# Gated memory read, expert self-attention, cross-attention and expert MLP layers

A Trainium2 kernel in raw Bass, and a series of changes to it. Each change is traced through the code, then its result is given.

The kernel handles four batch rows as two turns of two rows each. The sync engine loads `X`, `mem` and the mask for a turn, moves split operands through DRAM scratch and stores the result, while the tensor, scalar, vector and gpsimd engines each walk the same `stages()` list and run the handlers they own. Tensor engine results go into eight PSUM banks, which the scalar and vector engines empty; `claim` makes a bank wait for its earlier reader within a turn. Order between engines comes from semaphores: a `Signal` has a count per turn, and `waiter` waits for `it * signal.per + n`. `pair_done` counts setup and finished turns, and `out_stored` counts the stores of a turn.

## The inputs

The reference program's inputs, by name, type and shape:

~~~text
x: float32 [4, 256, 256]
ctx_1024: float32 [4, 256, 128]
pos_1xS: int32 [1, 256]
mask_BxS_ik0: int32 [4, 256]
L0_xattn_W_mem: float32 [256, 128]
L0_xattn_W_gate: float32 [256, 512]
L0_xattn_b_gate: float32 [256]
L0_xattn_norm_w: float32 [256]
L1_xattn_ln_in_w: float32 [256]
L1_xattn_ln_post_attn_w: float32 [256]
L1_xattn_ln_post_cross_w: float32 [256]
L1_xattn_v_qkv: float32 [256, 768]
L1_xattn_l_qkv: float32 [256, 768]
L1_xattn_v_dense: float32 [256, 256]
L1_xattn_l_dense: float32 [256, 256]
L1_xattn_cq_w: float32 [256, 128]
L1_xattn_ckv_w: float32 [128, 256]
L1_xattn_cdense_w: float32 [128, 256]
L1_xattn_v_gate: float32 [256, 688]
L1_xattn_v_up: float32 [256, 688]
L1_xattn_v_down: float32 [688, 256]
L1_xattn_l_gate: float32 [256, 688]
L1_xattn_l_up: float32 [256, 688]
L1_xattn_l_down: float32 [688, 256]
~~~

## The kernel

This version passes the check below. Parts that the changes do not touch are left out, as marked.

~~~python
from contextlib import ExitStack
import numpy as np
import concourse.bass as bass
from concourse import mybir
F32 = mybir.dt.float32
BF16 = mybir.dt.bfloat16
I32 = mybir.dt.int32
ALU = mybir.AluOpType
ACT = mybir.ActivationFunctionType
AX_X = mybir.AxisListType.X
P = 128
BATCH, S, D = 4, 256, 256
C = 128
NH = 16
HD = D // NH
CHD = C // NH
FF = 688
FF2 = 2 * FF
NF = -(-FF2 // P)
EPS = 1e-6
PAIR = 2 * S
NT = PAIR // P
DC = D // P
RING = 8
VW = 32
NEG = -1e30
SELF_Q = (0, 0, 0, 1, 1, 2)
SELF_K = (0, 1, 2, 0, 1, 0)
CROSS_Q = (0, 0, 0, 1, 1, 1, 2, 2, 2)
CROSS_K = (0, 1, 2, 0, 1, 2, 0, 1, 2)
SELF_ROWS = len(SELF_Q) * HD
CROSS_ROWS = len(CROSS_Q) * CHD
C_ID, C_MQ, C_MK, C_T, C_MIX, C_TAB = 0, P, 2 * P, 3 * P, 3 * P + 2, 3 * P + 4
C_END = C_TAB + 2 * 2 * HD
# ... lines 35 to 52 left out
def build(nc, t):
# ... lines 54 to 57 left out
    with ExitStack() as stack:
        def sb(name, shape, dt=F32):
            return stack.enter_context(nc.sbuf_tensor(name, shape, dt))
# ... lines 61 to 80 left out
        X = sb("X", [P, NT, D])
        mem = sb("mem", [P, NT, C])
        UT = sb("UT", [P, 2, DC, S])
# ... lines 84 to 87 left out
        TV = sb("TV", [P, 2, DC, S])
        TL = sb("TL", [P, 2, DC, S])
        QR = sb("QR", [P, NT, 2 * D])
# ... lines 91 to 94 left out
        H = shared[:, 0:2 * NF * PAIR].bitcast(F32).rearrange("p (i s) -> p i s", i=NF)
# ... lines 96 to 99 left out
        V = sb("V", [P, NT, NH, VW])
# ... lines 101 to 114 left out
        bank = [stack.enter_context(nc.psum_tensor(f"bank{j}", [P, 512], F32)) for j in range(8)]
        self_d = nc.dram_tensor("self_parts", [2, 2, 3, D, S], BF16, kind="Internal").ap()
        cross_d = nc.dram_tensor("cross_parts", [2, 2, 3, C, S], BF16, kind="Internal").ap()
        class Signal:
            def __init__(self, name, per=0):
                self.sem = stack.enter_context(nc.semaphore(name))
                self.per = per
# ... lines 122 to 127 left out
        prep_psum, prep_ready = Signal("prep_psum"), Signal("prep_ready")
        pair_done = Signal("pair_done", 1)
        x_loaded, mem_loaded = Signal("x_loaded", 16), Signal("mem_loaded", 16)
        mask_loaded, out_stored = Signal("mask_loaded", 16), Signal("out_stored", 16 * NT)
# ... lines 132 to 165 left out
        masks_ready = Signal("masks_ready", 1)
        v_step = Signal("v_step", V_STEPS)
        def waiter(eng, it):
            seen = {}
            def wait(signal, n):
                if seen.get(signal, 0) < n:
                    seen[signal] = n
                    eng.wait_ge(signal.sem, it * signal.per + n)
            return wait
# ... lines 175 to 187 left out
                yield ("attend", 0, 0, hg)
            after = [("unhead", 0, 0), ("ctxT", 0), ("dense", 0), ("norm", 2, 0)]
            for hg in range(4):
                yield ("attend", 0, 1, hg)
                yield after[hg]
            yield from (("uT", 0, 0), ("cq", 0), ("unhead", 0, 1), ("ctxT", 1), ("stack_cross", 0), ("dense", 1),
                        ("norm", 2, 1), ("uT", 0, 1), ("cq", 1), ("stack_cross", 1))
            for u in range(16):
                yield ("scores", 1, 0, u)
            for u in range(16):
                yield ("scores", 1, 1, u)
                if u == 3:
                    yield ("rows", 1, 0)
            yield ("rows", 1, 1)
            for hg in range(4):
                yield ("attend", 1, 0, hg)
            after = [("unhead", 1, 0), ("cdense", 0), ("norm", 3, 0), ("uT", 1, 0)]
            for hg in range(4):
                yield ("attend", 1, 1, hg)
                yield after[hg]
            yield from (("unhead", 1, 1), ("cdense", 1), ("norm", 3, 1), ("uT", 1, 1))
            yield from (("hidden", i) for i in range(NF))
            yield from (("down", n) for n in range(NT))
        def run(handlers):
            for name, *args in stages():
                if name in handlers:
                    handlers[name](*args)
        def split_no(kind, g=0):
            return {"ck": 0, "q": 1 + 2 * g, "k": 2 + 2 * g, "cq": 5 + g}[kind]
        def score_no(layer, g, u):
            return (24 + 16 * g if layer else 12 * g) + u
        NU = (3, 4)
        def exp_no(layer, g, hg, u):
            return (24 if layer else 0) + NU[layer] * (4 * g + hg) + u
        def head_no(layer, g, hg):
            return 8 * layer + 4 * g + hg
        block = stack.enter_context(nc.Block())
        @block.sync
        def _(sp):
            sp.dma_start(const[:], t["const"]).then_inc(c_loaded.sem, 16)
            sp.dma_start(w_mem[:], t["L0_xattn_W_mem"].rearrange("(c p) e -> p c e", p=P)).then_inc(gate_loaded.sem, 16)
            sp.dma_start(H[:, 0:DC, :],
                         t["L0_xattn_W_gate"].rearrange("(c p) f -> p c f", p=P)).then_inc(gate_loaded.sem, 16)
            def turn(it):
                wait = waiter(sp, it)
                if it > 0:
                    sp.wait_ge(pair_done.sem, it + 1)
                    sp.wait_ge(out_stored.sem, it * out_stored.per)
                sp.dma_start(X[:], x_d[it]).then_inc(x_loaded.sem, 16)
                sp.dma_start(mem[:], ctx_d[it]).then_inc(mem_loaded.sem, 16)
                sp.dma_start(maski[:].rearrange("p b s -> p (b s)"), mask_d[it].partition_broadcast(P)).then_inc(mask_loaded.sem, 16)
                def write(no, g, kind, src, width):
                    wait(parts_ready, no + 1)
                    for c in range(width // P):
                        dst = (self_d if width == D else cross_d)[kind, g][:, P * c:P * c + P, :]
                        sp.dma_start(dst.rearrange("p d t -> d p t"), src(c)).then_inc(scratch_w[no].sem, 16)
                def read(no, g, kind, dst, order, hd, width, signal):
                    n = 16 * (width // P) * (2 if no == 0 else 1)
                    sp.wait_ge(scratch_w[no].sem, it * n + n)
                    src = (self_d if width == D else cross_d)[kind, g]
                    for r, p in enumerate(order):
                        sp.dma_start(dst[hd * r:hd * r + hd], src[p].rearrange("(h d) t -> d h t", d=hd))\
                            .then_inc(signal.sem, 16)
                def split(kind, g):
                    no = split_no("qk"[kind], g)
                    write(no, g, kind, lambda c: parts[:, kind, c, :, S * g:S * g + S], D)
                def stack_self_(g):
                    for kind, dst, order in ((0, Qs[g], SELF_Q), (1, Ks[g], SELF_K)):
                        read(split_no("qk"[kind], g), g, kind, dst, order, HD, D, stack_self[g])
                def rows(layer, g):
                    wait(nm_ready, 2 * layer + g + 1)
                    top = (SELF_ROWS, CROSS_ROWS)[layer]
                    for j in range(2):
                        sp.dma_start(Qs[g][top + j:top + j + 1, :, :], nm_parts[:, g, j:j + 1, :])\
                            .then_inc(max_rows[g].sem, 16)
                def ckv():
                    for g in range(2):
                        write(0, g, 1, lambda c: ck_parts[:, :, S * g:S * g + S], C)
                def stack_cross_(g):
                    write(split_no("cq", g), g, 0, lambda c: cq_parts[:, :, S * g:S * g + S], C)
                    wait(st_psum, exp_no(0, g, 3, 2) + 1)
                    sp.dma_start(Ks[g][CROSS_ROWS:CROSS_ROWS + 2], Ks[g][SELF_ROWS:SELF_ROWS + 2])\
                        .then_inc(stack_cross[g].sem, 16)
                    read(0, g, 1, Ks[g], CROSS_K, CHD, C, stack_cross[g])
                    read(split_no("cq", g), g, 0, Qs[g], CROSS_Q, CHD, C, stack_cross[g])
                def down(n):
                    wait(out_ready, n + 1)
                    sp.dma_start(out_d[it][:, n, :], X[:, n, :]).then_inc(out_stored.sem, 16)
                run({"ckv": ckv, "split": split, "stack_self": stack_self_, "rows": rows,
                     "stack_cross": stack_cross_, "down": down})
            for it in range(2):
                turn(it)
            sp.wait_ge(out_stored.sem, 2 * out_stored.per)
        @block.gpsimd
        def _(pool):
            pool.memset(half[:, 0:2], -0.5).then_inc(consts_ready.sem, 1)
            pool.memset(half[:, 2:4], EPS).then_inc(consts_ready.sem, 1)
            def turn(it):
                wait = waiter(pool, it)
                def norm(k, g):
                    no, cols = 2 * k + g, slice(4 * k + 2 * g, 4 * k + 2 * g + 2)
                    wait(sumsq_ready, 2 * no + 2)
                    pool.tensor_tensor(var[:, cols], sumsq[:, cols], half[:, 2:4], ALU.add)\
                        .then_inc(var_ready.sem, 1)
                    wait(var_ready, no + 1)
                    pool.tensor_tensor(rstd[:, cols], var[:, cols], half[:, 0:2], ALU.pow).then_inc(rstd_ready.sem, 1)
                def fuse():
                    for k in range(2):
                        for g in range(2):
                            norm(k, g)
                def hidden(i):
                    wait(masks_ready, 1)
                    wait(silu_ready, i + 1)
                    if i >= 2:
                        wait(h_ready, i - 1)
                    rows = min(P, FF2 - P * i)
                    m = vm if P * i + rows <= FF else (lm if P * i >= FF else mixm)
                    pool.tensor_tensor(probs[0:rows, 2 + i % 2, :], probs[0:rows, i % 2, :],
                                       m[0:rows].rearrange("p b s -> p (b s)"), ALU.mult)\
                        .then_inc(silu_masked.sem, 1)
                run({"fuse": fuse, "norm": norm, "hidden": hidden})
            pool.wait_ge(consts_ready.sem, N_CONSTS)
            for it in range(2):
                turn(it)
        @block.scalar
        def _(act):
            for name, at in (("L0_xattn_norm_w", norm_w[:, 0]), ("L1_xattn_ln_in_w", norm_w[:, 1]),
                             ("L1_xattn_ln_post_cross_w", norm_w[:, 2]), ("L1_xattn_ln_post_attn_w", norm_w[:, 3]),
                             ("L0_xattn_b_gate", b_gate[:])):
                act.dma_start(at, t[name].partition_broadcast(P)).then_inc(vec_loaded.sem, 16)
            act.dma_start(posi[:], t["pos_1xS"][0].partition_broadcast(P)).then_inc(pos_loaded.sem, 16)
            act.dma_start(ckv_w[:], t["L1_xattn_ckv_w"]).then_inc(cross_loaded.sem, 16)
            act.dma_start(cq_w[:], t["L1_xattn_cq_w"].rearrange("(c p) e -> p c e", p=P)).then_inc(cross_loaded.sem, 16)
            act.dma_start(cdense[:], t["L1_xattn_cdense_w"]).then_inc(cross_loaded.sem, 16)
            for e, n in enumerate("vl"):
                act.dma_start(qkv[:, e], t[f"L1_xattn_{n}_qkv"].rearrange("(c p) n -> p c n", p=P)).then_inc(qkv_loaded.sem, 16)
            for e, n in enumerate("vl"):
                act.dma_start(dense[:, e], t[f"L1_xattn_{n}_dense"].rearrange("(c p) n -> p c n", p=P)).then_inc(dense_loaded.sem, 16)
            for k, w in enumerate(("gate", "up")):
                for e, n in enumerate("vl"):
                    act.dma_start(w_up[:, k, :, FF * e:FF * e + FF],
                                  t[f"L1_xattn_{n}_{w}"].rearrange("(c p) n -> p c n", p=P)).then_inc(mlp_loaded.sem, 16)
            full = FF // P
            edge = FF - full * P
            rest_l = (FF2 - (full + 1) * P) // P
            wv, wl = t["L1_xattn_v_down"], t["L1_xattn_l_down"]
            act.dma_start(w_down[:, 0:full, :], wv[0:full * P].rearrange("(c p) n -> p c n", p=P)).then_inc(mlp_loaded.sem, 16)
            act.dma_start(w_down[0:edge, full, :], wv[full * P:FF]).then_inc(mlp_loaded.sem, 16)
            act.dma_start(w_down[edge:P, full, :], wl[0:P - edge]).then_inc(mlp_loaded.sem, 16)
            act.dma_start(w_down[:, full + 1:full + 1 + rest_l, :],
                          wl[P - edge:P - edge + rest_l * P].rearrange("(c p) n -> p c n", p=P)).then_inc(mlp_loaded.sem, 16)
            last = FF2 - (NF - 1) * P
            act.dma_start(w_down[0:last, NF - 1, :], wl[FF - last:FF]).then_inc(mlp_loaded.sem, 16)
            def turn(it):
                wait = waiter(act, it)
                def xT():
                    for c in range(DC):
                        wait(xT_psum, c + 1)
                        nc.scalar.copy(UT[:, :, c, :], bank[c][:].rearrange("p (g s) -> p g s", g=2))\
                            .then_inc(xT_ready.sem, 1)
                def y():
                    wait(y_psum, 1)
                    nc.scalar.copy(yT[:], bank[3][:]).then_inc(y_ready.sem, 1)
                def first(no, dst, src, scale):
                    wait(split_psum, no + 1)
                    nc.scalar.activation(dst, src, ACT.Copy, scale=scale).then_inc(first_part.sem, 1)
                def ckv():
                    first(0, ck_parts[:, 0, :], bank[4][:], 1.0)
                    wait(cv_psum, 1)
                    nc.scalar.copy(Vc[:].rearrange("p n h w -> p (n h) w")[:, :, 0:CHD],
                                   bank[5][:].rearrange("p (h w) -> p h w", w=CHD)).then_inc(cv_ready.sem, 1)
                def scores0():
                    for n in range(NT):
                        wait(nm0_ready, n // 2 + 1)
                        nc.scalar.activation(normed[:, n, :], bank[6 + n // 2][:, S * (n % 2):S * (n % 2) + S],
                                             ACT.Exp, bias=nm0[:, n:n + 1], scale=float(D) ** -0.5,
                                             accum_out=l0[:, n:n + 1]).then_inc(e0_ready.sem, 1)
                def probsT():
                    for g in range(2):
                        wait(pT_psum, g + 1)
                        nc.scalar.copy(TV[:, g].rearrange("p c s -> p (c s)"), bank[g][:]).then_inc(pT_ready.sem, 1)
                def square(k, n):
                    wait(fused, 4 * k + n + 1)
                    if k > 0:
                        wait(sumsq_ready, 4 * k + n - 3)
                    nc.scalar.activation(QR[:, n, 0:D] if k < 2 else gated[:, n, :], X[:, n, :], ACT.Square, scale=float(D) ** -0.5,
                                         accum_out=sumsq[:, 4 * k + n:4 * k + n + 1]).then_inc(sumsq_ready.sem, 1)
                def fuse():
                    for n in range(NT):
                        wait(pre_gate, n + 1)
                        nc.scalar.activation(gated[:, n, :], gated[:, n, :], ACT.Sigmoid).then_inc(gate_ready.sem, 1)
                    for k in range(2):
                        for n in range(NT):
                            square(k, n)
                def norm(k, g):
                    square(k, 2 * g)
                    square(k, 2 * g + 1)
                def qkv_(g):
                    wait(v_psum, g + 1)
                    nc.scalar.copy(V[:, 2 * g:2 * g + 2].rearrange("p n h w -> p (n h) w")[:, :, 0:HD],
                                   bank[6 + g][:].rearrange("p (h w) -> p h w", w=HD)).then_inc(v_ready.sem, 1)
                def split(kind, g):
                    first(split_no("qk"[kind], g), parts[:, kind, :, 0, S * g:S * g + S],
                          bank[2 * g + kind][:].rearrange("p (c s) -> p c s", c=DC), (float(HD) ** -0.5, 1.0)[kind])
                def rows(layer, g):
                    no = 2 * layer + g
                    wait(nm_psum, no + 1)
                    if no >= 2:
                        act.wait_ge(max_rows[g].sem, it * max_rows[g].per + 32)
                    nc.scalar.copy(nm_parts[:, g, 0, :], bank[6][0:NH, 0:S]).then_inc(nm_hi.sem, 1)
                def attend(layer, g, hg):
                    for u in range(NU[layer]):
                        no = exp_no(layer, g, hg, u)
                        wait(st_psum, no + 1)
                        if no >= RING:
                            wait(pv_psum, pv_of(no - RING) + 1)
                        nc.scalar.activation(probs[:, no % RING, :], bank[2 + no % 2][:], ACT.Exp).then_inc(e_ready.sem, 1)
                def pv_of(no):
                    if no < 24:
                        return no // 3
                    return 8 + (no - 24) // 4
                def uT(which, g):
                    no = 2 * which + g
                    wait(uT_psum, no + 1)
                    nc.scalar.copy(UT[:, g].rearrange("p c s -> p (c s)"), bank[6][:]).then_inc(uT_ready.sem, 1)
                def cq(g):
                    first(split_no("cq", g), cq_parts[:, 0, S * g:S * g + S], bank[7][:, 0:S], float(np.float32(1.0 / np.sqrt(CHD))))
                def cdense_(g):
                    wait(cT_psum, 2 + g + 1)
                    nc.scalar.copy(yT[:, S * g:S * g + S], bank[6][:, 0:S]).then_inc(cT_ready.sem, 1)
                def hidden(i):
                    wait(gu_psum, 2 * i + 1)
                    if i >= 2:
                        wait(silu_masked, i - 1)
                    else:
                        wait(pv_psum, 16)
                    rows = min(P, FF2 - P * i)
                    nc.scalar.activation(probs[0:rows, i % 2, :], bank[2 * (i % 3)][0:rows, :], ACT.Silu)\
                        .then_inc(silu_ready.sem, 1)
                run({"xT": xT, "y": y, "ckv": ckv, "scores0": scores0, "probsT": probsT, "fuse": fuse,
                     "norm": norm, "qkv": qkv_, "split": split, "rows": rows, "attend": attend, "uT": uT,
                     "cq": cq, "cdense": cdense_, "hidden": hidden})
            act.wait_ge(prep_ready.sem, 4)
            for it in range(2):
                act.wait_ge(pair_done.sem, it + 1)
                turn(it)
        @block.vector
        def _(dve):
            steps = [0]
            def pre(ins):
                steps[0] += 1
                ins.then_inc(pre_step.sem, 1)
                dve.wait_ge(pre_step.sem, steps[0])
            for g in range(2):
                dve.memset(Ks[g][SELF_ROWS:SELF_ROWS + 2], 1.0).then_inc(consts_ready.sem, 1)
            for v in (V, Vc):
                pre(dve.memset(v[:], 0.0))
                dve.memset(v[:].rearrange("p n h w -> p (n h) w")[:, :, HD:HD + 1], 1.0).then_inc(consts_ready.sem, 1)
            dve.memset(vm[:], 0.0).then_inc(consts_ready.sem, 1)
            dve.wait_ge(c_loaded.sem, 16)
            dve.tensor_copy(bconst[:], const[:, 0:3 * P]).then_inc(consts_ready.sem, 1)
            dve.wait_ge(pos_loaded.sem, 16)
            pos, wrap = gated[:, 0, :], gated[:, 1, :]
            pre(dve.tensor_copy(pos, posi[:]))
            pre(dve.tensor_scalar(wrap, pos, 0.0, float(S), ALU.is_lt, ALU.mult))
            pre(dve.tensor_tensor(pos, pos, wrap, ALU.add))
            pre(dve.tensor_scalar(pos, pos, 0.0, float(S - 1), ALU.max, ALU.min))
            for c in range(2):
                dve.tensor_scalar(normed[:, c, :], pos, const[:, C_T + c:C_T + c + 1], None, ALU.is_equal)\
                    .then_inc(onehot_ready.sem, 1)
            dve.wait_ge(trig_psum.sem, 1)
            dve.tensor_copy(trig[:].rearrange("p n w -> p (n w)"), bank[0][:, 0:4 * HD]).then_inc(prep_ready.sem, 1)
            dve.wait_ge(prep_psum.sem, 1)
            dve.tensor_copy(w_gateT[:].rearrange("p c d -> p (c d)"), bank[1][:]).then_inc(prep_ready.sem, 1)
            dve.tensor_copy(gated[:, 2:4, :].rearrange("p c d -> p (c d)"), bank[2][:]).then_inc(prep_ready.sem, 1)
            dve.tensor_copy(w_memT[:], bank[3][:, 0:D]).then_inc(prep_ready.sem, 1)
            dve.wait_ge(prep_psum.sem, 2)
            dve.tensor_copy(w_gatem[:], bank[4][:, 0:D]).then_inc(prep_ready.sem, 1)
            dve.wait_ge(vec_loaded.sem, 5 * 16)
            dve.wait_ge(prep_ready.sem, 5)
            def turn(it):
                wait = waiter(dve, it)
                chain = [0]
                def step(ins):
                    chain[0] += 1
                    ins.then_inc(v_step.sem, 1)
                    wait(v_step, chain[0])
                def masks():
                    wait(mask_loaded, 16)
                    step(dve.tensor_scalar(is_one[:], maski[:], 1.0, None, ALU.is_equal))
                    step(dve.tensor_tensor(vm[:, :, 0:S - 1], is_one[:, :, 0:S - 1], is_one[:, :, 1:S], ALU.mult))
                    dve.tensor_scalar(lm[:], vm[:], -1.0, 1.0, ALU.mult, ALU.add).then_inc(v_step.sem, 1)
                    chain[0] += 1
                    dve.tensor_scalar(mixm[:], vm[:], const[:, C_MIX:C_MIX + 1], const[:, C_MIX + 1:C_MIX + 2],
                                      ALU.mult, ALU.add).then_inc(masks_ready.sem, 1)
                def memT_():
                    wait(memT_psum, 1)
                    dve.tensor_copy(memT[:], bank[2][:]).then_inc(memT_ready.sem, 1)
                def split_rest(no, parts_of, src, scale, left):
                    wait(first_part, no + 1)
                    step(dve.scalar_tensor_tensor(left, src, scale, parts_of(0), ALU.mult, ALU.subtract))
                    step(dve.tensor_copy(parts_of(1), left))
                    dve.tensor_tensor(parts_of(2), left, parts_of(1), ALU.subtract).then_inc(parts_ready.sem, 1)
                def ckv():
                    split_rest(0, lambda p: ck_parts[:, p, :], bank[4][:], 1.0, rest[:])
# ... lines 493 to 504 left out
                def am():
                    for g in range(2):
                        wait(am_psum, g + 1)
                        dve.tensor_copy(TL[:, g, 0, :], bank[2 + g][:, 0:S]).then_inc(am_ready.sem, 1)
                def scale_norm(k, n, dst, signal):
                    wait(rstd_ready, 2 * k + n // 2 + 1)
                    col = 4 * k + n
                    dve.scalar_tensor_tensor(dst, X[:, n, :], rstd[:, col:col + 1], norm_w[:, k, :],
                                             ALU.mult, ALU.mult).then_inc(signal.sem, 1)
# ... lines 514 to 527 left out
                def masked(psum, g, signal):
                    src = psum[:].rearrange("p (c s) -> p c s", c=DC)
                    for m, dst in ((vm, TV), (lm, TL)):
                        ins = dve.tensor_tensor(dst[:, g], src, m[:, g:g + 1, :].to_broadcast([P, DC, S]), ALU.mult)
                    ins.then_inc(signal.sem, 1)
                def normT(g):
                    wait(nT_psum, g + 1)
                    masked(bank[g], g, nT_ready)
# ... lines 536 to 551 left out
                def split(kind, g):
                    split_rest(split_no("qk"[kind], g), lambda p: parts[:, kind, :, p, S * g:S * g + S],
                               bank[2 * g + kind][:].rearrange("p (c s) -> p c s", c=DC),
                               (float(HD) ** -0.5, 1.0)[kind], rest[:].rearrange("p (c s) -> p c s", c=DC))
                    wait(parts_ready, split_no("qk"[kind], g) + 1)
# ... lines 557 to 568 left out
                def rows(layer, g):
                    no = 2 * layer + g
                    wait(nm_hi, no + 1)
                    dve.tensor_tensor(nm_parts[:, g, 1, :], bank[6][0:NH, 0:S], nm_parts[:, g, 0, :], ALU.subtract)\
                        .then_inc(nm_ready.sem, 1)
                def attend(layer, g, hg):
                    no = head_no(layer, g, hg)
                    wait(pv_psum, no + 1)
                    if no >= 4:
                        wait(hT_psum, 2 * (no // 4))
                    dve.tensor_copy(heads[:, hg, :], bank[4 + no % 2][:, 0:S]).then_inc(heads_ready.sem, 1)
                def unhead(layer, g):
                    w = (HD, CHD)[layer]
                    for j in range(2):
                        no = 4 * layer + 2 * g + j
                        wait(hT_psum, no + 1)
                        src = bank[6 + j][:].rearrange("p (h w) -> p h w", w=VW)
                        step(dve.reciprocal(rsum[:].rearrange("p (h o) -> p h o", o=1), src[:, :, HD:HD + 1]))
                        dst = normed[:, 2 * g + j, 0:NH * w].rearrange("p (h w) -> p h w", w=w)
                        dve.tensor_tensor(dst, src[:, :, 0:w],
                                          rsum[:].rearrange("p (h o) -> p h o", o=1).to_broadcast([P, NH, w]), ALU.mult)\
                            .then_inc(ctx_ready.sem, 1)
                        wait(ctx_ready, no + 1)
                def ctxT(g):
                    wait(cT_psum, g + 1)
                    masked(bank[6], g, cT_ready)
                def add(k, no, g):
                    wait(proj_psum, no + 1)
                    x = X[:, 2 * g:2 * g + 2, :].rearrange("p n d -> p (n d)")
                    dve.tensor_tensor(x, bank[7][:], x, ALU.add).then_inc(fused.sem, 2)
                def norm(k, g):
                    for n in (2 * g, 2 * g + 1):
                        wait(fused, 4 * k + 2 * g + 2)
                        scale_norm(k, n, normed[:, n, :], normed_ready)
                def cq(g):
                    split_rest(split_no("cq", g), lambda p: cq_parts[:, p, S * g:S * g + S], bank[7][:, 0:S],
                               float(np.float32(1.0 / np.sqrt(CHD))), rest[:, 0:S])
                    wait(parts_ready, split_no("cq", g) + 1)
                def hidden(i):
                    rows = min(P, FF2 - P * i)
                    wait(silu_masked, i + 1)
                    wait(gu_psum, 2 * i + 2)
                    dve.tensor_tensor(H[0:rows, i, :], bank[2 * (i % 3) + 1][0:rows, :], probs[0:rows, 2 + i % 2, :],
                                      ALU.mult).then_inc(h_ready.sem, 1)
                def down(n):
                    wait(down_psum, n + 1)
                    dve.tensor_tensor(X[:, n, :], bank[(6, 7, 0, 1)[n]][:, 0:D], X[:, n, :], ALU.add)\
                        .then_inc(out_ready.sem, 1)
                    if n == NT - 1:
                        wait(out_ready, NT)
                        dve.sem_inc(pair_done.sem, 1)
                run({"masks": masks, "memT": memT_, "ckv": ckv, "scores0": scores0, "am": am, "fuse": fuse,
                     "normT": normT, "qkv": qkv_, "split": split, "scores": scores, "rows": rows,
                     "attend": attend, "unhead": unhead, "ctxT": ctxT, "dense": lambda g: add(2, g, g),
                     "norm": norm, "cq": cq, "cdense": lambda g: add(3, 2 + g, g), "hidden": hidden, "down": down})
                pass
            dve.sem_inc(pair_done.sem, 1)
            for it in range(2):
                dve.wait_ge(pair_done.sem, it + 1)
                turn(it)
        @block.tensor
        def _(pe):
            def mm(out, lhsT, rhs, start, stop, **kw):
                return nc.tensor.matmul(out, lhsT, rhs, start=start, stop=stop, **kw)
            pe.wait_ge(c_loaded.sem, 16)
            pe.wait_ge(gate_loaded.sem, 32)
            for h in range(2):
                for c in range(DC):
                    for r in range(DC):
                        nc.tensor.transpose(bank[1 + h][:, D * c + P * r:D * c + P * r + P],
                                            H[:, r, D * h + P * c:D * h + P * c + P], ident)
            for c in range(DC):
                last = nc.tensor.transpose(bank[3][:, P * c:P * c + P], w_mem[:, c, :], ident)
            last.then_inc(prep_psum.sem, 1)
            pe.wait_ge(onehot_ready.sem, 2)
            for n in range(2):
                for c in range(2):
                    last = mm(bank[0][:, 2 * HD * n:2 * HD * n + 2 * HD], normed[:, c, P * n:P * n + P],
                              const[:, C_TAB + 2 * HD * c:C_TAB + 2 * HD * c + 2 * HD], c == 0, c == 1)
            last.then_inc(trig_psum.sem, 1)
            pe.wait_ge(prep_ready.sem, 3)
            for c in range(DC):
                last = mm(bank[4][:, 0:D], w_mem[:, c, :], gated[:, 2 + c, :], c == 0, c == DC - 1)
            last.then_inc(prep_psum.sem, 1)
            pe.wait_ge(prep_ready.sem, 5)
            pe.wait_ge(consts_ready.sem, N_CONSTS)
            def turn(it):
                wait = waiter(pe, it)
                reader = {}
                def claim(b, signal=None, n=0):
                    if b in reader and reader[b][0] is not None:
                        wait(*reader[b])
                    reader[b] = (signal, n)
                def tile(w, n):
                    return lambda c: w[:, n // 2, c, P * (n % 2):P * (n % 2) + P]
                def xT():
                    wait(x_loaded, 16)
                    for c in range(DC):
                        claim(c, xT_ready, c + 1)
                        for n in range(NT):
                            last = nc.tensor.transpose(bank[c][:, P * n:P * n + P], X[:, n, P * c:P * c + P], ident)
                        last.then_inc(xT_psum.sem, 1)
                def memT_():
                    wait(mem_loaded, 16)
                    claim(2, memT_ready, 1)
                    for n in range(NT):
                        last = nc.tensor.transpose(bank[2][:, P * n:P * n + P], mem[:, n, :], ident)
                    last.then_inc(memT_psum.sem, 1)
                def y():
                    wait(xT_ready, 2)
                    claim(3, y_ready, 1)
                    for c in range(DC):
                        last = mm(bank[3][:].rearrange("p (g s) -> p g s", g=2), w_mem[:, c, :], UT[:, :, c, :], c == 0, c == DC - 1)
                    last.then_inc(y_psum.sem, 1)
                def ckv():
                    wait(memT_ready, 1)
                    pe.wait_ge(cross_loaded.sem, 48)
                    claim(4, parts_ready, 1)
                    mm(bank[4][:], ckv_w[:, 0:C], memT[:], True, True).then_inc(split_psum.sem, 1)
# ... lines 688 to 699 left out
                def gate_x(g):
                    for n in (2 * g, 2 * g + 1):
                        claim(4 + n, fused, n + 1)
                        for c in range(DC):
                            mm(bank[4 + n][:, 0:D], tile(UT, n)(c), w_gateT[:, c, :], c == 0, False)
# ... lines 705 to 713 left out
                def am():
                    for g in range(2):
                        wait(pT_ready, g + 1)
                        claim(2 + g, am_ready, g + 1)
                        for k in range(2):
                            last = mm(bank[2 + g][:, 0:S], mem[:, 2 * g + k, :], TV[:, g, k, :], k == 0, k == 1)
                        last.then_inc(am_psum.sem, 1)
                def gate_m():
                    for n in range(NT):
                        wait(am_ready, n // 2 + 1)
                        a = tile(TL, n)(0)
                        mm(bank[4 + n][:, 0:D], a, w_gatem[:], False, True)
                        mm(bank[4 + n][:, D:2 * D], a, w_memT[:], True, True).then_inc(gate_psum.sem, 1)
                def transposed(b, g, width, cols, signal):
                    for c in range(width // P):
                        for j in range(2):
                            last = nc.tensor.transpose(bank[b][:, S * c + P * j:S * c + P * j + P],
                                                       normed[:, 2 * g + j, P * c:P * c + P], ident)
                    last.then_inc(signal.sem, 1)
                def normT(g):
                    wait(normed_ready, 2 * g + 2)
                    claim(g, nT_ready, g + 1)
                    transposed(g, g, D, None, nT_psum)
                def experts(out, n, w, cols):
                    for e, src in enumerate((TV, TL)):
                        for c in range(DC):
                            last = mm(out, tile(src, n)(c), w[:, e, c, cols], e == 0 and c == 0, e == 1 and c == DC - 1)
                    return last
                def qkv_(g):
                    pe.wait_ge(qkv_loaded.sem, 32)
                    wait(nT_ready, g + 1)
                    claim(6 + g, v_ready, g + 1)
# ... lines 746 to 789 left out
                def rows(layer, g):
                    wait(max_ready, score_no(layer, g, (12, 16)[layer]))
                    claim(6, nm_ready, 2 * layer + g + 1)
                    for j in range(2):
                        last = nc.tensor.transpose(bank[6][0:NH, P * j:P * j + P], negmax[:, g, j, :], ident)
                    last.then_inc(nm_psum.sem, 1)
# ... lines 796 to 857 left out
                def ctxT(g):
                    wait(ctx_ready, 2 * g + 2)
                    claim(6, cT_ready, g + 1)
                    transposed(6, g, D, None, cT_psum)
                def dense_(g):
                    pe.wait_ge(dense_loaded.sem, 32)
                    wait(cT_ready, g + 1)
                    claim(7, fused, 8 + 2 * g + 2)
                    for n in (2 * g, 2 * g + 1):
                        last = experts(bank[7][:, D * (n % 2):D * (n % 2) + D], n, dense, slice(0, D))
                    last.then_inc(proj_psum.sem, 1)
                def uT(which, g):
                    wait(normed_ready, 4 + 4 * which + 2 * g + 2)
                    claim(6, uT_ready, 2 * which + g + 1)
                    transposed(6, g, D, None, uT_psum)
                def cq(g):
                    wait(uT_ready, g + 1)
                    claim(7, parts_ready, split_no("cq", g) + 1)
                    for c in range(DC):
                        last = mm(bank[7][:, 0:S], cq_w[:, c, :], UT[:, g, c, :], c == 0, c == DC - 1)
                    last.then_inc(split_psum.sem, 1)
                def cdense_(g):
                    wait(ctx_ready, 4 + 2 * g + 2)
                    claim(6, cT_ready, 2 + g + 1)
                    transposed(6, g, C, None, cT_psum)
                    wait(cT_ready, 2 + g + 1)
                    claim(7, fused, 12 + 2 * g + 2)
                    for n in (2 * g, 2 * g + 1):
                        last = mm(bank[7][:, D * (n % 2):D * (n % 2) + D], yT[:, P * n:P * n + P], cdense[:], True, True)
                    last.then_inc(proj_psum.sem, 1)
                def hidden(i):
                    if i == 0:
                        pe.wait_ge(mlp_loaded.sem, 9 * 16)
                        wait(uT_ready, 4)
                    rows = min(P, FF2 - P * i)
                    for k in range(2):
                        b = 2 * (i % 3) + k
                        claim(b, (silu_ready, h_ready)[k], i + 1)
                        for c in range(DC):
                            last = mm(bank[b][0:rows, :].rearrange("p (g s) -> p g s", g=2),
                                      w_up[:, k, c, P * i:P * i + rows], UT[:, :, c, :], c == 0, c == DC - 1)
                        last.then_inc(gu_psum.sem, 1)
                def down(n):
                    b = (6, 7, 0, 1)[n]
                    claim(b)
                    for i in range(NF):
                        wait(h_ready, i + 1)
                        rows = min(P, FF2 - P * i)
                        last = mm(bank[b][:, 0:D], H[0:rows, i, P * n:P * n + P], w_down[0:rows, i, :], i == 0, i == NF - 1)
                    last.then_inc(down_psum.sem, 1)
                run({"xT": xT, "memT": memT_, "y": y, "ckv": ckv, "scores0": scores0, "gate_x": gate_x,
                     "probsT": probsT, "am": am, "gate_m": gate_m, "normT": normT, "qkv": qkv_, "split": split,
                     "scores": scores, "rows": rows, "attend": attend, "unhead": unhead, "ctxT": ctxT,
                     "dense": dense_, "uT": uT, "cq": cq, "cdense": cdense_, "hidden": hidden, "down": down})
            for it in range(2):
                pe.wait_ge(pair_done.sem, it + 1)
                turn(it)
V_STEPS = 39
N_CONSTS = 8
_INS = ["x", "ctx_1024", "pos_1xS", "mask_BxS_ik0", "L0_xattn_W_mem", "L0_xattn_W_gate", "L0_xattn_b_gate",
        "L0_xattn_norm_w", "L1_xattn_ln_in_w", "L1_xattn_ln_post_attn_w", "L1_xattn_ln_post_cross_w",
        "L1_xattn_v_qkv", "L1_xattn_l_qkv", "L1_xattn_v_dense", "L1_xattn_l_dense", "L1_xattn_cq_w",
        "L1_xattn_ckv_w", "L1_xattn_cdense_w", "L1_xattn_v_gate", "L1_xattn_v_up", "L1_xattn_v_down",
        "L1_xattn_l_gate", "L1_xattn_l_up", "L1_xattn_l_down"]
def kernel(**inputs):
    import concourse.bacc as bacc
    from concourse.bass_utils import run_bass_kernel_spmd
    nc = bacc.Bacc("TRN2", target_bir_lowering=False, num_devices=1)
    arrays, tensors = {}, {}
    named = {name: np.ascontiguousarray(inputs[name]) for name in _INS}
    named["const"] = constants()
    for name, a in named.items():
        arrays[f"in_{name}"] = a
        tensors[name] = nc.dram_tensor(f"in_{name}", a.shape, mybir.dt.from_np(a.dtype), kind="ExternalInput").ap()
    tensors["out"] = nc.dram_tensor("out", (BATCH, S, D), F32, kind="ExternalOutput").ap()
    build(nc, tensors)
    r = run_bass_kernel_spmd(nc, [arrays], core_ids=[0])
    return r.results[0]["out"]
~~~

## The check

Each version is built for the chip and then run in the instruction-level simulator with its race detector on. The run must end, and the outputs must be finite and agree with the reference within bounds. A version can fail by a data race (a PSUM bank conflict among them), a semaphore race, a deadlock, NaN or inf, wrong values, a read of memory that it has not written, or a refusal by the build. The simulator fills memory that was never written with NaN and refuses most reads of bytes that still belong to an earlier tile.

## Change 1, to the kernel above

~~~diff
--- before.py
+++ after.py
@@ -231,7 +231,7 @@
             def turn(it):
                 wait = waiter(sp, it)
                 if it > 0:
-                    sp.wait_ge(pair_done.sem, it + 1)
+                    sp.wait_ge(pair_done.sem, it)
                     sp.wait_ge(out_stored.sem, it * out_stored.per)
                 sp.dma_start(X[:], x_d[it]).then_inc(x_loaded.sem, 16)
                 sp.dma_start(mem[:], ctx_d[it]).then_inc(mem_loaded.sem, 16)
@@ -307,7 +307,7 @@
                         .then_inc(silu_masked.sem, 1)
                 run({"fuse": fuse, "norm": norm, "hidden": hidden})
             pool.wait_ge(consts_ready.sem, N_CONSTS)
-            for it in range(2):
+            with pool.Fori(0, 2) as it:
                 turn(it)
         @block.scalar
         def _(act):
@@ -428,8 +428,8 @@
                      "norm": norm, "qkv": qkv_, "split": split, "rows": rows, "attend": attend, "uT": uT,
                      "cq": cq, "cdense": cdense_, "hidden": hidden})
             act.wait_ge(prep_ready.sem, 4)
-            for it in range(2):
-                act.wait_ge(pair_done.sem, it + 1)
+            with act.Fori(0, 2) as it:
+                act.wait_ge(pair_done.sem, it)
                 turn(it)
         @block.vector
         def _(dve):
@@ -909,8 +909,8 @@
                      "probsT": probsT, "am": am, "gate_m": gate_m, "normT": normT, "qkv": qkv_, "split": split,
                      "scores": scores, "rows": rows, "attend": attend, "unhead": unhead, "ctxT": ctxT,
                      "dense": dense_, "uT": uT, "cq": cq, "cdense": cdense_, "hidden": hidden, "down": down})
-            for it in range(2):
-                pe.wait_ge(pair_done.sem, it + 1)
+            with pe.Fori(0, 2) as it:
+                pe.wait_ge(pair_done.sem, it)
                 turn(it)
 V_STEPS = 39
 N_CONSTS = 8
~~~

The scalar, tensor and gpsimd engines run their two turns in `Fori` loops, and those of `sp`, `act` and `pe` that wait on `pair_done` wait for one less. Two things are to be checked: whether every turn-1 write to `X`, `mem`, `maski` and the PSUM banks follows their turn-0 uses, and whether turn 0 on `act` and `pe` starts only after the setup results it uses are complete.

In turn 1 `sp` asks for `pair_done` 1, which the setup increment already supplies, so `sp.wait_ge(out_stored.sem, it * out_stored.per)` decides. It asks for 64, everything that turn 0's four stores post, and store `n` is issued behind `wait(out_ready, n + 1)`. Four `out_ready` counts place the vector engine's last additions in the past, with its bank and `maski` reads ahead of them in a strict FIFO. Those additions waited for `down_psum`. TensorE completes matmuls in order, so its reads of `X` and `mem` are over, and `h_ready` 11 puts ACT's last `Silu` earlier through `silu_masked`. The loads follow all this, and `xT` writes banks only at `x_loaded` 32.

For turn 0, `pe` has already waited for `prep_ready` 5, all five setup copies, and for `consts_ready` 8. `act` waits for `prep_ready` 4, and every printed handler of its turn first waits for a signal of that turn, such as `xT_psum`. The printed reader of `norm_w`, the vector engine, waits for `vec_loaded` itself. Setup is therefore complete where it is used.

Verdict: it passes the check.

Result: the version passed the check.

## Change 2, on top of change 1

~~~diff
--- before.py
+++ after.py
@@ -621,10 +621,9 @@
                      "normT": normT, "qkv": qkv_, "split": split, "scores": scores, "rows": rows,
                      "attend": attend, "unhead": unhead, "ctxT": ctxT, "dense": lambda g: add(2, g, g),
                      "norm": norm, "cq": cq, "cdense": lambda g: add(3, 2 + g, g), "hidden": hidden, "down": down})
-                pass
-            dve.sem_inc(pair_done.sem, 1)
-            for it in range(2):
-                dve.wait_ge(pair_done.sem, it + 1)
+                assert chain[0] == V_STEPS, chain[0]
+            with dve.Fori(0, 2) as it:
+                dve.wait_ge(pair_done.sem, it)
                 turn(it)
         @block.tensor
         def _(pe):
~~~

The vector engine's two turns become a `Fori` loop with an assertion on `chain[0]`, its increment of `pair_done` before the loop is removed, and its wait drops to `it`. Two things are to be checked: whether each engine's `pair_done` threshold matches the count of increments left, and whether `v_step` advances by exactly `V_STEPS` per turn, so that the `it * signal.per + n` thresholds hold in both turns.

One increment of `pair_done` is left, in `down`, executed at `n == NT - 1` after `wait(out_ready, NT)`. The count is 0 during turn 0 and 1 after it. `act`, `pe` and `dve` ask for 0 and then 1; `sp` skips turn 0 and asks for 1. Each turn-1 wait is met by the end of turn 0. Turn 0 needs no count: `pe` stands behind `prep_ready` 5 and `consts_ready` 8, `dve` behind `vec_loaded` 80 and `prep_ready` 5, and `act` behind signals of the turn.

`step` and `masks` advance `chain[0]` and `v_step` together, and `chain` is created inside `turn`. The version it starts from is a passing one, and its unrolled turn 1 already waits for 39 + n. With fewer than 39 steps, turn 1's first wait for 40 would never be met. With more, that wait would be met early and leave a same-engine read-after-write open, which the Trainium skill's page "VectorE: DVE Perf Modes" says is unsafe without a semaphore. A turn therefore has 39 steps, the assertion holds, and `it` yields the same thresholds.

Verdict: it passes the check.

Result: the version passed the check.

## Change 3, on top of change 2

~~~diff
--- before.py
+++ after.py
@@ -231,7 +231,7 @@
             def turn(it):
                 wait = waiter(sp, it)
                 if it > 0:
-                    sp.wait_ge(pair_done.sem, it)
+                    sp.wait_ge(pair_done.sem, it + 1)
                     sp.wait_ge(out_stored.sem, it * out_stored.per)
                 sp.dma_start(X[:], x_d[it]).then_inc(x_loaded.sem, 16)
                 sp.dma_start(mem[:], ctx_d[it]).then_inc(mem_loaded.sem, 16)
@@ -429,7 +429,7 @@
                      "cq": cq, "cdense": cdense_, "hidden": hidden})
             act.wait_ge(prep_ready.sem, 4)
             with act.Fori(0, 2) as it:
-                act.wait_ge(pair_done.sem, it)
+                act.wait_ge(pair_done.sem, it + 1)
                 turn(it)
         @block.vector
         def _(dve):
@@ -622,8 +622,9 @@
                      "attend": attend, "unhead": unhead, "ctxT": ctxT, "dense": lambda g: add(2, g, g),
                      "norm": norm, "cq": cq, "cdense": lambda g: add(3, 2 + g, g), "hidden": hidden, "down": down})
                 assert chain[0] == V_STEPS, chain[0]
+            dve.sem_inc(pair_done.sem, 1)
             with dve.Fori(0, 2) as it:
-                dve.wait_ge(pair_done.sem, it)
+                dve.wait_ge(pair_done.sem, it + 1)
                 turn(it)
         @block.tensor
         def _(pe):
@@ -909,7 +910,7 @@
                      "scores": scores, "rows": rows, "attend": attend, "unhead": unhead, "ctxT": ctxT,
                      "dense": dense_, "uT": uT, "cq": cq, "cdense": cdense_, "hidden": hidden, "down": down})
             with pe.Fori(0, 2) as it:
-                pe.wait_ge(pair_done.sem, it)
+                pe.wait_ge(pair_done.sem, it + 1)
                 turn(it)
 V_STEPS = 39
 N_CONSTS = 8
~~~

The vector engine increments `pair_done` once before its loop again, and `sp`, `act`, `dve` and `pe` wait on it for `it + 1` instead of `it`. Two things are to be checked: whether each `it + 1` threshold is reached exactly when the previous turn, or the setup, has finished, and whether the increment before `dve.Fori` is executed once, after the vector engine's setup.

`pair_done` now has two sources on the vector engine: one increment before the loop and one in `down` at the end of each turn. The count is 1 after setup, 2 after turn 0 and 3 after turn 1. `act`, `pe` and `dve` ask for 1 in turn 0 and 2 in turn 1, and `sp` asks for 2 before it loads turn 1. The 2 comes from turn 0's `down`, after `wait(out_ready, NT)`, so all four additions have completed. Nothing in turn 0 uses a load of turn 1, so no wait depends on its own turn.

`dve.sem_inc(pair_done.sem, 1)` stands at the level of the `with` line and outside its body, so it is executed once. Ahead of it are `dve.wait_ge(vec_loaded.sem, 5 * 16)` and `dve.wait_ge(prep_ready.sem, 5)`. The five `prep_ready` increments are attached to the copies into `trig`, `w_gateT`, `gated`, `w_memT` and `w_gatem`, so each fires at completion of its copy. The increment follows finished setup copies, and the constants have their own count: `pe` waits for `consts_ready` 8 before its loop.

Verdict: it passes the check.

Result: the version passed the check.

## Change 4, to the kernel above

~~~diff
--- before.py
+++ after.py
@@ -307,7 +307,7 @@
                         .then_inc(silu_masked.sem, 1)
                 run({"fuse": fuse, "norm": norm, "hidden": hidden})
             pool.wait_ge(consts_ready.sem, N_CONSTS)
-            for it in range(2):
+            with pool.Fori(0, 2) as it:
                 turn(it)
         @block.scalar
         def _(act):
@@ -621,9 +621,9 @@
                      "normT": normT, "qkv": qkv_, "split": split, "scores": scores, "rows": rows,
                      "attend": attend, "unhead": unhead, "ctxT": ctxT, "dense": lambda g: add(2, g, g),
                      "norm": norm, "cq": cq, "cdense": lambda g: add(3, 2 + g, g), "hidden": hidden, "down": down})
-                pass
+                assert chain[0] == V_STEPS, chain[0]
             dve.sem_inc(pair_done.sem, 1)
-            for it in range(2):
+            with dve.Fori(0, 2) as it:
                 dve.wait_ge(pair_done.sem, it + 1)
                 turn(it)
         @block.tensor
@@ -909,7 +909,7 @@
                      "probsT": probsT, "am": am, "gate_m": gate_m, "normT": normT, "qkv": qkv_, "split": split,
                      "scores": scores, "rows": rows, "attend": attend, "unhead": unhead, "ctxT": ctxT,
                      "dense": dense_, "uT": uT, "cq": cq, "cdense": cdense_, "hidden": hidden, "down": down})
-            for it in range(2):
+            with pe.Fori(0, 2) as it:
                 pe.wait_ge(pair_done.sem, it + 1)
                 turn(it)
 V_STEPS = 39
~~~

The gpsimd, vector and tensor engines run their two turns in `Fori` loops, with an assertion on `chain[0]`, while `sp` and `act` keep Python loops. Two things are to be checked: whether every semaphore wait in a looped body gets the same per-turn threshold as in the unrolled code, and whether `v_step` receives exactly `V_STEPS` increments in each turn of the vector engine.

Each call of `turn(it)` makes a new `waiter` with an empty `seen`, and on `pe` a new `reader`, so the unrolled code carried nothing from turn 0 into turn 1. In the printed bodies of `pool`, `dve` and `pe`, `it` enters only as `it * signal.per + n` and in the `pair_done` waits. With `it` in a register, `x_loaded` gives 16 and 32, `masks_ready` 1 and 2, and `pair_done` 1 and 2, the unrolled values. The fixed waits `cross_loaded` 48, `qkv_loaded` 32, `dense_loaded` 32 and `mlp_loaded` 144 count loads that `act` issues once, and stay true in turn 1. The increment before the vector loop remains outside it.

`step` raises `chain[0]` and `v_step` by one each, and `masks` does the same by hand for `lm`. Turn 1 of the passing kernel already waits for 39 + n. A turn of fewer steps would leave its first wait, for 40, unmet forever; a longer one would let that wait pass before its own instruction finished, a race. The count is therefore 39, and the assertion is satisfied while the body is traced.

Verdict: it passes the check.

Result: the version passed the check.

## Change 5, to the kernel above

~~~diff
--- before.py
+++ after.py
@@ -909,8 +909,8 @@
                      "probsT": probsT, "am": am, "gate_m": gate_m, "normT": normT, "qkv": qkv_, "split": split,
                      "scores": scores, "rows": rows, "attend": attend, "unhead": unhead, "ctxT": ctxT,
                      "dense": dense_, "uT": uT, "cq": cq, "cdense": cdense_, "hidden": hidden, "down": down})
-            for it in range(2):
-                pe.wait_ge(pair_done.sem, it + 1)
+            with pe.Fori(0, 2) as it:
+                pe.wait_ge(pair_done.sem, it)
                 turn(it)
 V_STEPS = 39
 N_CONSTS = 8
~~~

The tensor engine's two turns become a `Fori` loop, and its wait on `pair_done` before each turn drops from `it + 1` to `it`. Two things are to be checked: whether the `x_loaded` wait in `xT` keeps turn-1 writes to the PSUM banks behind the turn-0 reads, and whether the `prep_ready` and `consts_ready` waits cover all the setup that the tensor engine's turn 0 needs.

For `it` = 1 the tensor engine asks for `pair_done` 1, which setup has already given. `reader` is new in each turn, so the first `claim` of a bank waits for nothing. `xT` waits for `x_loaded` 32, and `memT_` for `mem_loaded` 32. `sp` issues both loads only after `pair_done` 2 and `out_stored` 64. The second `pair_done` comes after `wait(out_ready, NT)`, with all the vector engine's turn-0 bank reads ahead of it in a strict FIFO. ACT's last bank read is the `Silu` of `hidden(10)`; it feeds `silu_masked`, then `h_ready` 11, then `down`, before `out_ready`. Turn-1 transposes therefore write banks whose readers have finished.

Before the loop `pe` waits for `prep_ready` 5. Those five counts belong to the vector copies out of banks 0 to 4, so the setup banks are free and `w_gateT`, `w_memT` and `w_gatem` are filled. `consts_ready` 8 is two gpsimd memsets, two for `Ks`, one each for `V`, `Vc` and `vm`, and the copy to `bconst`. The other weights have waits of their own, such as `cross_loaded` 48. Turn 0 lacks no setup result that the printed handlers of `pe` read.

Verdict: it passes the check.

Result: the version passed the check.

## Change 6, to the kernel above

~~~diff
--- before.py
+++ after.py
@@ -428,8 +428,8 @@
                      "norm": norm, "qkv": qkv_, "split": split, "rows": rows, "attend": attend, "uT": uT,
                      "cq": cq, "cdense": cdense_, "hidden": hidden})
             act.wait_ge(prep_ready.sem, 4)
-            for it in range(2):
-                act.wait_ge(pair_done.sem, it + 1)
+            with act.Fori(0, 2) as it:
+                act.wait_ge(pair_done.sem, it)
                 turn(it)
         @block.vector
         def _(dve):
~~~

The scalar engine's two turns become a `Fori` loop, and its wait on `pair_done` before each turn drops from `it + 1` to `it`. Two things are to be checked: whether the wait on `xT_psum` keeps the scalar engine's turn-1 writes, `UT` first, behind all turn-0 uses, and whether turn 0 on `act` touches setup buffers such as `gated` and `normed` only after their setup uses end.

In turn 1 `act` asks for `pair_done` 1, already given by setup, so its handlers' own waits decide. `xT` writes `UT` after `wait(xT_psum, c + 1)`, on a count that `pe` raises behind its transposes. `pe` still waits for `pair_done` 2 and then, in `xT`, for `x_loaded` 32; the vector engine gives the second `pair_done` only after `wait(out_ready, NT)`. The turn-0 reads of `UT` by TensorE lie before its `down` matmuls, which complete in program order and precede `out_ready`. The other printed handlers of `act` also open with a wait for a signal of the turn, such as `y_psum`, `split_psum`, `nm0_ready`, `pre_gate` or `st_psum`.

In setup, TensorE reads `normed` for `trig` and `gated[:, 2:4]` for `w_gatem`; the copies of those two results carry the first and fifth `prep_ready` increments. `act` writes `normed` in `scores0` behind `nm0_ready` and `gated` in `fuse` behind `pre_gate`. The engines that feed it turn data, `pe` and `dve`, enter turn 0 only after `prep_ready` 5 and `pair_done` 1. Both buffers are free of setup uses by then.

Verdict: it passes the check.

Result: the version passed the check.

## Change 7, on top of change 2

~~~diff
--- before.py
+++ after.py
@@ -231,7 +231,7 @@
             def turn(it):
                 wait = waiter(sp, it)
                 if it > 0:
-                    sp.wait_ge(pair_done.sem, it)
+                    sp.wait_ge(pair_done.sem, it + 1)
                     sp.wait_ge(out_stored.sem, it * out_stored.per)
                 sp.dma_start(X[:], x_d[it]).then_inc(x_loaded.sem, 16)
                 sp.dma_start(mem[:], ctx_d[it]).then_inc(mem_loaded.sem, 16)
~~~

The sync engine's wait on `pair_done` before turn 1 rises from `it` to `it + 1`, with the other engines' waits and all increments left alone. Two things are to be checked: whether `pair_done` can reach the value that `sp` awaits before turn 1's loads are issued, and whether the vector engine's increment in `down` can occur without the `x_loaded` and `mask_loaded` signals of that later turn.

The version it starts from has one increment of `pair_done`, in `down`, executed once per turn at `n == NT - 1`. The count is 0 through turn 0, 1 after it, and 2 only when the vector engine ends turn 1. `sp` skips the wait for `it` = 0; for `it` = 1 it now asks for 2, and the loads of `X`, `mem` and `maski` for turn 1 stand below that line. `act`, `pe` and `dve` ask for 1, so turn 0 lets them into turn 1.

There the vector engine's `masks` waits for `mask_loaded` at 1 * 16 + 16 = 32, and `xT` on `pe` waits for `x_loaded` 32. Each semaphore holds 16, from the single load of turn 0. The vector engine cannot pass `masks`, so it never reaches the increment in `down`, and `pair_done` stays at 1. `sp` waits for the vector engine's second increment; the vector engine waits for a load that `sp` has yet to issue. `pe` stands at `x_loaded`, and `act` gets no new `xT_psum`. The circle is closed and no engine can move.

Verdict: it deadlocks.

Result: the version deadlocked.

~~~text
DeadlockException: Deadlock detected!
simulate(): machine quiescent with 32 timeline(s) still parked — deadlock:
  core 0 I-1000: parked on SemWait { wait: SyncWait { sync_type: semaphore, id: 117, ant_name: Some("mask_loaded"), wait_mode: sem_ge_reg, wait_value: None, wait_reg: Some("DVE_tmp_997") }, receive_overhead_ns: 7 }
  core 0 I-170: parked on SemWait { wait: SyncWait { sync_type: semaphore, id: 114, ant_name: Some("pair_done"), wait_mode: sem_ge_imm, wait_value: Some(2), wait_reg: None }, receive_overhead_ns: 0 }
  core 0 I-1780: parked on DeviceAcquire { device: Engine { engine: PE, component: WAIT_STAGE }, role: OTHER, parts: DeviceParts { mask: 65535, mode: 0 } }
[cut]
~~~

## Change 8, on top of change 6

~~~diff
--- before.py
+++ after.py
@@ -307,7 +307,7 @@
                         .then_inc(silu_masked.sem, 1)
                 run({"fuse": fuse, "norm": norm, "hidden": hidden})
             pool.wait_ge(consts_ready.sem, N_CONSTS)
-            for it in range(2):
+            with pool.Fori(0, 2) as it:
                 turn(it)
         @block.scalar
         def _(act):
@@ -429,7 +429,7 @@
                      "cq": cq, "cdense": cdense_, "hidden": hidden})
             act.wait_ge(prep_ready.sem, 4)
             with act.Fori(0, 2) as it:
-                act.wait_ge(pair_done.sem, it)
+                act.wait_ge(pair_done.sem, it + 1)
                 turn(it)
         @block.vector
         def _(dve):
~~~

The gpsimd engine's two turns become a `Fori` loop, and the scalar engine's wait on `pair_done` inside its existing loop returns from `it` to `it + 1`. Two things are to be checked: whether `pair_done` reaches `it + 1` before each scalar turn without depending on that turn, and whether the gpsimd waits on `sumsq_ready`, `var_ready`, `silu_ready` and `h_ready` get correct thresholds in both turns.

The vector loop and its increments are those of the kernel: one `dve.sem_inc(pair_done.sem, 1)` after setup and one in each turn's `down`. `act` asks for 1 and then 2. The first needs `pos_loaded` and `vec_loaded`, whose transfers `act` issues before its loop, and `prep_ready` 5. The second needs `out_ready` 4 of turn 0, to which `act` contributes only turn-0 work. No scalar turn is awaited by the count that admits it.

On gpsimd, `it` appears only in `it * signal.per + n`, and `waiter` is new in each call, so the register form gives the unrolled thresholds. Within a turn, `norm` has `no` = `2 * k + g`, and columns `2 * no` and `2 * no + 1` are filled after `2 * no + 2` increments of `sumsq_ready`. Each `norm` adds one `var_ready` and waits for `no + 1`, which orders `var` before the `pow`. `hidden(i)` waits for `silu_ready` `i + 1`, and for `h_ready` `i - 1` once `i >= 2`, so the product of `i - 2` has read slot `2 + i % 2`. These hold in both turns.

Verdict: it passes the check.

Result: the version passed the check.
